# A change to a kernel

A Trainium2 kernel in Tile for eight cores. Each change is traced through the code before it is run; then its result is given, and at the end why.

## The inputs

From the reference program:

~~~python
kernel_name = 'mk_recurrent_d1_jaxref_r4_7fe1a6'
~~~

The reference program's inputs, by name, type and shape, before any split over the cores:

~~~text
L0_attn_u: bfloat16 [8, 1024, 256]
L0_attn_in_proj_w: bfloat16 [1156, 256]
L0_attn_conv_w: bfloat16 [640, 4]
L0_attn_conv_b: bfloat16 [640]
L0_attn_dt_bias: bfloat16 [4]
L0_attn_A_log: bfloat16 [4]
L0_attn_D: bfloat16 [4]
L0_attn_rms_w: bfloat16 [512]
L0_attn_out_w: bfloat16 [256, 512]
L0_ffn_gate_w: bfloat16 [16, 256]
L0_ffn_w_gate: bfloat16 [16, 256, 128]
L0_ffn_w_up: bfloat16 [16, 256, 128]
L0_ffn_w_down: bfloat16 [16, 128, 256]
L0_ffn_ws_gate: bfloat16 [256, 128]
L0_ffn_ws_up: bfloat16 [256, 128]
L0_ffn_ws_down: bfloat16 [128, 256]
~~~

## The kernel

This version passes the check below. Lines that stand in the diff are not repeated here, as marked.

~~~python
import concourse.bass as bass
import concourse.tile as tile
from concourse import mybir
from concourse.libnrt import (
    PhysicalAddress,
    get_dma_mask_from_physical,
    logical_to_physical_core_id,
)
AF = mybir.ActivationFunctionType
OP = mybir.AluOpType
BF = mybir.dt.bfloat16
F32 = mybir.dt.float32
I32 = mybir.dt.int32
U32 = mybir.dt.uint32
AX = mybir.AxisListType
ET = mybir.EngineType
L = 1024
H = 256
# ... lines 19 to 25 stand in the diff
    nc = tc.nc
    out = outs[0]
    u = ins["L0_attn_u"]
    V, S, G, T = nc.vector, nc.scalar, nc.gpsimd, nc.tensor
    order = mybir.DependencyInfo(mybir.DependencyClass.NoSync, mybir.DependencyReason.DATA)
    def after(inst, dep):
        tc.add_manual_dep(inst.ins, dep.ins.name, order, reason="engine order")
    with (
# ... lines 34 to 39 stand in the diff
        def mm():
# ... lines 41 to 72 stand in the diff
            for i, nm in enumerate(("w_gate", "w_up")):
                nc.sync.dma_start(out=W[:, 0:E, i, k * 128 : (k + 1) * 128], in_=ins["L0_ffn_" + nm][:, k * 128 : (k + 1) * 128, :].rearrange("e p m -> p e m"))
        nc.sync.dma_start(out=W[:, 0:E, 2], in_=ins["L0_ffn_w_down"][:].rearrange("e p h -> p e h"))
        ident = cp.tile([128, 128], BF, name="ident")
        tri = cp.tile([128, 128], BF, name="tri")
# ... lines 78 to 98 stand in the diff
            V.bn_stats(out=st[:, c, :], in_=x[:, c, :])
# ... lines 100 to 109 stand in the diff
            for q in range(2):
                ps = tpb()
                for hh in range(2):
                    for c in range(4):
                        T.transpose(ps[:, (hh * 4 + c) * 128 : (hh * 4 + c + 1) * 128], src[:, q * 4 + c, hh * 128 : (hh + 1) * 128], ident[:])
                copy(out=dst[:, :, q * 512 : (q + 1) * 512], in_=ps[:].rearrange("p (a b) -> p a b", a=2))
        gdT = cp.tile([128, 2, 20], BF, name="gdT")
        ps = tpb()
        for hh in range(2):
            T.transpose(ps[:, hh * 20 : hh * 20 + 20], small[:, hh * 128 : (hh + 1) * 128], ident[0:20, 0:20])
        S.copy(out=gdT[:], in_=ps[:, 0:40].rearrange("p (a b) -> p a b", a=2))
        transpose_tokens(x, xT, S.copy)
        WT = cp.tile([128, 2, 1152], BF, name="WT")
        for e0, ne in ((5, 4), (4, 1), (0, 4)):
            ps = tpb()
            for hh in range(2):
                for e in range(ne):
                    T.transpose(ps[:, (hh * ne + e) * 128 : (hh * ne + e + 1) * 128], winp[:, e0 + e, hh * 128 : (hh + 1) * 128], ident[:])
            S.copy(out=WT[:, :, e0 * 128 : (e0 + ne) * 128], in_=ps[:, 0 : 256 * ne].rearrange("p (a b) -> p a b", a=2))
        sgps = mm()
        for hh in range(2):
            T.matmul(sgps[:, 0:16], lhsT=ones[:], rhs=gdT[:, hh, 0:16], start=(hh == 0), stop=(hh == 1))
        sgw = cp.tile([128, E], F32, name="sgw")
        S.copy(out=sgw[:], in_=sgps[:, 0:16])
        lps = mm()
        for c in range(8):
            for hh in range(2):
                T.matmul(lps[:, c * E : (c + 1) * E], lhsT=xT[:, hh, c * 128 : (c + 1) * 128], rhs=gdT[:, hh, 0:16], start=(hh == 0), stop=(hh == 1))
        lg = cp.tile([128, 8, E], F32, name="lg")
        V.tensor_tensor(out=lg[:], in0=sgw[:, None, :].broadcast_to([128, 8, E]), in1=nmean[:, :, None].broadcast_to([128, 8, E]), op=OP.mult)
        V.tensor_tensor(out=lg[:], in0=lg[:], in1=lps[:, 0:128].rearrange("p (c e) -> p c e", c=8), op=OP.add)
        mx = cp.tile([128, 8, 8], F32, name="mx")
        ix = cp.tile([128, 8, 8], U32, name="ix")
        for c in range(8):
            V.max(out=mx[:, c, :], in_=lg[:, c, :])
            V.max_index(out=ix[:, c, :], in_max=mx[:, c, :], in_values=lg[:, c, :])
        ixf = cp.tile([128, 8, 2], F32, name="ixf")
        V.tensor_copy(out=ixf[:], in_=ix[:, :, 0:2])
        oh = cp.tile([128, 2, 8, E], BF, name="oh")
        for k in range(2):
            V.tensor_tensor(out=oh[:, k], in0=ioe[:, None, :].broadcast_to([128, 8, E]), in1=ixf[:, :, k : k + 1].broadcast_to([128, 8, E]), op=OP.is_equal)
        msk = cp.tile([128, 8, E], BF, name="msk")
        V.tensor_tensor(out=msk[:], in0=oh[:, 0], in1=oh[:, 1], op=OP.add)
        rps = mm()
        T.matmul(rps[:, 0:128], lhsT=slt[:], rhs=msk[:].rearrange("p c e -> p (c e)"), start=True, stop=False, skip_group_check=True)
        for c in range(7):
            T.matmul(rps[:, (c + 1) * E : 128].rearrange("p (c e) -> p c e", e=E), lhsT=ones[:], rhs=msk[:, c : c + 1, :].broadcast_to([128, 7 - c, E]), start=False, stop=(c == 6), skip_group_check=True)
        nps = mm()
        for c in range(8):
            T.matmul(nps[:, 0:E], lhsT=ones[:], rhs=msk[:, c, :], start=(c == 0), stop=(c == 7))
        nbi = cp.tile([128, E], I32, name="nbi")
        V.tensor_scalar(out=nbi[:], in0=nps[:, 0:E], scalar1=127.0, scalar2=None, op0=OP.add)
        V.tensor_single_scalar(out=nbi[:], in_=nbi[:], scalar=7, op=OP.arith_shift_right)
        nbf = cp.tile([128, E], F32, name="nbf")
        V.tensor_copy(out=nbf[:], in_=nbi[:])
        one16 = cp.tile([128, E], F32, name="one16")
        V.memset(one16[:], 1.0)
        incl = cp.tile([128, E], F32, name="incl")
        V.tensor_tensor_scan(out=incl[:], data0=one16[:], data1=nbf[:], initial=0.0, op0=OP.mult, op1=OP.add)
        offs = cp.tile([128, E], F32, name="offs")
        V.tensor_tensor(out=offs[:], in0=incl[:], in1=nbf[:], op=OP.subtract)
        V.tensor_scalar(out=offs[:], in0=offs[:], scalar1=128.0, scalar2=None, op0=OP.mult)
        rk = cp.tile([128, 8, E], F32, name="rk")
        V.tensor_tensor(out=rk[:], in0=rps[:, 0:128].rearrange("p (c e) -> p c e", c=8), in1=offs[:, None, :].broadcast_to([128, 8, E]), op=OP.add)
        rk2 = cp.tile([128, 2, 8, E], F32, name="rk2")
        V.tensor_tensor(out=rk2[:], in0=oh[:], in1=rk[:, None].broadcast_to([128, 2, 8, E]), op=OP.mult)
        posf = cp.tile([128, 2, 8], F32, name="posf")
        V.reduce_sum(out=posf[:], in_=rk2[:], axis=AX.X)
        pos = cp.tile([128, 2, 8], I32, name="pos")
        V.tensor_copy(out=pos[:], in_=posf[:])
        cmp = cp.tile([1, 32, E], F32, name="cmp")
        V.tensor_tensor(out=cmp[:], in0=incl[0:1, None, :].broadcast_to([1, 32, E]), in1=iob[:, :, None].broadcast_to([1, 32, E]), op=OP.is_le)
        bxf = cp.tile([1, 32], F32, name="bxf")
        V.reduce_sum(out=bxf[:], in_=cmp[:], axis=AX.X)
        bx = cp.tile([1, 32], I32, name="bx")
        V.tensor_copy(out=bx[:], in_=bxf[:])
        for c in range(8):
            V.tensor_scalar(out=xn[:, c, :], in0=x[:, c, :], scalar1=nmean[:, c : c + 1], scalar2=rstd[:, c : c + 1], op0=OP.add, op1=OP.mult)
        transpose_tokens(xn, xnT, V.tensor_copy)
        dps = mm()
        for c in range(8):
            for hh in range(2):
                T.matmul(dps[:, c * NH : (c + 1) * NH], lhsT=xnT[:, hh, c * 128 : (c + 1) * 128], rhs=gdT[:, hh, 16:20], start=(hh == 0), stop=(hh == 1))
        dtr = cp.tile([128, 8, NH], F32, name="dtr")
        V.tensor_tensor(out=dtr[:], in0=dps[:, 0:32].rearrange("p (c h) -> p c h", c=8), in1=hv[:, None, 0, :].broadcast_to([128, 8, NH]), op=OP.add)
        sp_i = S.activation(dtr[:], dtr[:], AF.Softplus)
        ea = cp.tile([128, NH], F32, name="ea")
# ... lines 197 to 231 stand in the diff
        V.tensor_scalar(out=sg[:], in0=sg[:], scalar1=-87.0, scalar2=None, op0=OP.max)
        last_exp = S.activation(sg[:], sg[:], AF.Exp, scale=-1.0)
        V.tensor_scalar(out=sg[:], in0=sg[:], scalar1=1.0, scalar2=None, op0=OP.add)
        V.reciprocal(out=sg[:], in_=sg[:])
        ssum = cp.tile([128, 8], F32, name="ssum")
        V.tensor_tensor(out=ssum[:], in0=sg[:, :, 0], in1=sg[:, :, 1], op=OP.add)
        V.tensor_scalar(out=ssum[:], in0=ssum[:], scalar1=1e-20, scalar2=None, op0=OP.add)
        V.reciprocal(out=ssum[:], in_=ssum[:])
        rw = cp.tile([128, 8, 2], F32, name="rw")
        V.tensor_tensor(out=rw[:], in0=sg[:], in1=ssum[:, :, None].broadcast_to([128, 8, 2]), op=OP.mult)
# ... lines 242 to 252 stand in the diff
                if c + k > 0:
                    tc.declare_no_dep(i.ins, group="sc", reason="distinct rows")
                tc.add_to_no_dep_group("sc", i.ins)
        _, regs = nc.values_load_multi_w_load_instructions(bx[0:1, 0:NB], engines=[ET.PE], min_val=0, max_val=E, skip_runtime_bounds_check_because="a count over 16 experts")
        def expert_group(b0):
            n = min(4, NB - b0)
            xb = xp.tile([128, 4, H], BF, name="xb")
            nc.sync.dma_start(out=xb[:, 0:n, :], in_=xs[b0 * 128 : (b0 + n) * 128, :].rearrange("(b p) h -> p b h", p=128))
            eob = xp.tile([128, 4, H], BF, name="eob")
            tp = tpb()
            for hh in range(2):
                for b in range(n):
                    T.transpose(tp[:, (hh * 4 + b) * 128 : (hh * 4 + b + 1) * 128], xb[:, b, hh * 128 : (hh + 1) * 128], ident[:])
            xt = wp.tile([128, 2, 4, 128], BF, name="xt")
            V.tensor_copy(out=xt[:, :, 0:n, :], in_=tp[:].rearrange("p (a b i) -> p a b i", a=2, b=4)[:, :, 0:n, :])
            gu = (mm(), mm())
            for b in range(n):
                for w in range(2):
                    for hh in range(2):
                        T.matmul(gu[w][:, b * 128 : (b + 1) * 128], lhsT=W[:, bass.ds(regs[b0 + b], 1), w, hh * 128 : (hh + 1) * 128].rearrange("p o m -> p (o m)"), rhs=xt[:, hh, b, :], start=(hh == 0), stop=(hh == 1))
            a = wp.tile([128, 512], BF, name="a")
            after(S.activation(a[:, 0 : n * 128], gu[0][:, 0 : n * 128], AF.Silu), last_exp)
            am = wp.tile([128, 512], BF, name="am")
            V.tensor_tensor(out=am[:, 0 : n * 128], in0=a[:, 0 : n * 128], in1=gu[1][:, 0 : n * 128], op=OP.mult)
            for b in range(0, n, 2):
                m = min(2, n - b)
                o = mm()
                for j in range(m):
# ... lines 281 to 295 stand in the diff
        CT0 = cp.tile([128, L], BF, name="CT0")
        G.memset(CT0[64:128, :], 0.0)
        ash = cp.tile([128, L], BF, name="ash")
        def project(q):
            sl = slice(q * 512, (q + 1) * 512)
            for e in (4, 0, 1, 2, 3):
# ... lines 302 to 308 stand in the diff
                after(S.activation(xc[:, e, sl], ps[:], AF.Silu, bias=cbT[:, e : e + 1]), last_exp)
            nc.sync.dma_start(out=CT0[0:64, sl], in_=xc[64:128, 4, sl])
            for h in range(NH):
                ps = mm()
                for hh in range(2):
                    T.matmul(ps[:], lhsT=WT[:, hh, h * 128 : (h + 1) * 128], rhs=xnT[:, hh, sl], start=(hh == 0), stop=(hh == 1))
                after(S.activation(zt[:, h, sl], ps[:], AF.Tanh, scale=0.5), last_exp)
        def shared(q):
            sl = slice(q * 512, (q + 1) * 512)
            gu = (mm(), mm())
            for w in range(2):
                for hh in range(2):
                    T.matmul(gu[w][:], lhsT=W[:, E, w, hh * 128 : (hh + 1) * 128], rhs=xnT[:, hh, sl], start=(hh == 0), stop=(hh == 1))
            a = wp.tile([128, 512], BF, name="a")
            after(S.activation(a[:], gu[0][:], AF.Silu), last_exp)
            V.tensor_tensor(out=ash[:, sl], in0=a[:], in1=gu[1][:], op=OP.mult)
        s_all = cp.tile([128, 8, H], BF, name="s_all")
        rr = cp.tile([128, 8], F32, name="rr")
# ... lines 327 to 349 stand in the diff
            yp = mm()
            for h in range(NH):
                o = yp[:, h * 128 : (h + 1) * 128]
# ... lines 353 to 410 stand in the diff
                    lg0 = arm.logical
                    base = lg0 - lg0 % 8
                    phys = [logical_to_physical_core_id(base + r, arm.node_id_4, trn_type="TRN2") for r in range(8)]
                    masks = [get_dma_mask_from_physical(phys[r], phys[0]) for r in range(8)]
                    if lg0 % 8 == 0:
# ... lines 416 to 424 stand in the diff
~~~

## The check

Each version is built for the chip and then run in the instruction-level simulator with its race detector on. The run must end, and the outputs must be finite and agree with the reference within bounds. A version can fail by a data race, a semaphore race, a deadlock, NaN or inf, wrong values, a read of memory that it has not written, or a refusal by the build. The simulator fills memory that was never written with NaN and refuses most reads of bytes that still belong to an earlier tile. Tile gives a tile its slot at its first write; tiles of one tag take their slots in the order in which the code first writes them, while other ready work may be reordered; a deadlock over slots is found when the kernel is built.

## Change 1, to the kernel above

~~~diff
--- before.py
+++ after.py
@@ -19,7 +19,7 @@
 NH = 4
 E = 16
 NB = 31
-PIECES = [(0, 3), (3, 6), (6, 8)]
+PIECES = [(0, 2), (2, 4), (4, 6), (6, 8)]
 def input_shard_spec():
     return {"L0_attn_u": (("core_a", "core_b", "hbm"), None, None)}
 def kernel(tc, ins, outs):
@@ -34,6 +34,8 @@
         tc.tile_pool(name="const", bufs=1) as cp,
         tc.tile_pool(name="work", bufs=2) as wp,
         tc.tile_pool(name="xp", bufs=3) as xp,
+        tc.tile_pool(name="rp", bufs=1) as rp,
+        tc.tile_pool(name="xbp", bufs=3) as xbp,
         tc.tile_pool(name="ps", bufs=6, space=bass.MemoryType.PSUM) as pp,
         tc.tile_pool(name="pst", bufs=2, space=bass.MemoryType.PSUM) as pt,
     ):
@@ -41,32 +43,32 @@
             return pp.tile([128, 512], F32, name="mm")
         def tpb():
             return pt.tile([128, 1024], BF, name="tpb")
+        wi = ins["L0_attn_in_proj_w"]
         x = cp.tile([128, 8, H], BF, name="x")
+        small = cp.tile([20, H], BF, name="small")
+        cw = cp.tile([128, 5, 4], BF, name="cw")
+        hv = cp.tile([128, 3, NH], BF, name="hv")
+        winp = cp.tile([128, 9, H], BF, name="winp")
+        cbT = cp.tile([128, 5], BF, name="cbT")
+        ow = cp.tile([128, 2, 512], BF, name="ow")
+        rmsw = cp.tile([128, 4], BF, name="rmsw")
+        W = cp.tile([128, E + 1, 3, 256], BF, name="W")
         for c in range(0, 8, 2):
-            nc.sync.dma_start(
+            (nc.sync, nc.scalar)[c // 2 % 2].dma_start(
                 out=x[:, c : c + 2, :],
                 in_=u[0, c * 128 : (c + 2) * 128, :].rearrange("(c p) h -> p c h", p=128),
             )
-        wi = ins["L0_attn_in_proj_w"]
-        small = cp.tile([20, H], BF, name="small")
         nc.scalar.dma_start(out=small[0:16, :], in_=ins["L0_ffn_gate_w"][:, :])
-        nc.scalar.dma_start(out=small[16:20, :], in_=wi[1152:1156, :])
-        cw = cp.tile([128, 5, 4], BF, name="cw")
+        nc.sync.dma_start(out=small[16:20, :], in_=wi[1152:1156, :])
         nc.scalar.dma_start(out=cw[:], in_=ins["L0_attn_conv_w"][:, :].rearrange("(e p) k -> p e k", p=128))
-        hv = cp.tile([128, 3, NH], BF, name="hv")
-        nc.scalar.dma_start(out=hv[:, 0, :], in_=ins["L0_attn_dt_bias"][:].partition_broadcast(128))
-        nc.scalar.dma_start(out=hv[:, 1, :], in_=ins["L0_attn_A_log"][:].partition_broadcast(128))
-        nc.scalar.dma_start(out=hv[:, 2, :], in_=ins["L0_attn_D"][:].partition_broadcast(128))
-        winp = cp.tile([128, 9, H], BF, name="winp")
-        nc.sync.dma_start(out=winp[:], in_=wi[0:1152, :].rearrange("(e p) h -> p e h", p=128))
-        cbT = cp.tile([128, 5], BF, name="cbT")
+        nc.sync.dma_start(out=winp[:, 4:9, :], in_=wi[512:1152, :].rearrange("(e p) h -> p e h", p=128))
+        nc.sync.dma_start(out=winp[:, 0:4, :], in_=wi[0:512, :].rearrange("(e p) h -> p e h", p=128))
+        for i, nm in enumerate(("dt_bias", "A_log", "D")):
+            nc.sync.dma_start(out=hv[:, i, :], in_=ins["L0_attn_" + nm][:].partition_broadcast(128))
         nc.sync.dma_start(out=cbT[:], in_=ins["L0_attn_conv_b"][:].rearrange("(e p) -> p e", p=128))
-        ow = cp.tile([128, 2, 512], BF, name="ow")
+        nc.sync.dma_start(out=rmsw[:], in_=ins["L0_attn_rms_w"][:].rearrange("(c p) -> p c", p=128))
         nc.sync.dma_start(out=ow[:], in_=ins["L0_attn_out_w"][:, :].rearrange("(o p) c -> p o c", p=128))
-        rmsw = cp.tile([128, 4], BF, name="rmsw")
-        nc.sync.dma_start(out=rmsw[:], in_=ins["L0_attn_rms_w"][:].rearrange("(c p) -> p c", p=128))
-        W = cp.tile([128, E + 1, 3, 256], BF, name="W")
-        for i, (nm, sh) in enumerate((("w_gate", "ws_gate"), ("w_up", "ws_up"))):
+        for i, sh in enumerate(("ws_gate", "ws_up")):
             nc.sync.dma_start(out=W[:, E, i].rearrange("p (k m) -> p k m", k=2), in_=ins["L0_ffn_" + sh][:, :].rearrange("(k p) m -> p k m", p=128))
         nc.sync.dma_start(out=W[:, E, 2], in_=ins["L0_ffn_ws_down"][:, :])
         for k in range(2):
@@ -78,21 +80,33 @@
         ustr = cp.tile([128, 128], BF, name="ustr")
         slt = cp.tile([128, 128], BF, name="slt")
         ones = cp.tile([128, 128], BF, name="ones")
+        nones = cp.tile([128, 128], BF, name="nones")
         V.memset(ones[:], 1.0)
+        V.memset(nones[:], -1.0)
         G.affine_select(out=ident[:], in_=ones[:], pattern=[[-1, 128]], compare_op=OP.is_equal, fill=0.0, base=0, channel_multiplier=1)
+        ioe = cp.tile([128, E], F32, name="ioe")
+        G.iota(ioe[:], pattern=[[1, E]], base=0, channel_multiplier=0, allow_small_or_imprecise_dtypes=True)
+        iob = cp.tile([1, 32], F32, name="iob")
+        G.iota(iob[:], pattern=[[1, 32]], base=0, channel_multiplier=0, allow_small_or_imprecise_dtypes=True)
+        G.affine_select(out=slt[:], in_=ones[:], pattern=[[1, 128]], compare_op=OP.is_gt, fill=0.0, base=0, channel_multiplier=-1)
         G.affine_select(out=tri[:], in_=ones[:], pattern=[[1, 128]], compare_op=OP.is_ge, fill=0.0, base=0, channel_multiplier=-1)
         G.affine_select(out=ustr[:], in_=ones[:], pattern=[[-1, 128]], compare_op=OP.is_gt, fill=0.0, base=0, channel_multiplier=1)
-        G.affine_select(out=slt[:], in_=ones[:], pattern=[[1, 128]], compare_op=OP.is_gt, fill=0.0, base=0, channel_multiplier=-1)
+        nbig = cp.tile([128, 128], BF, name="nbig")
+        V.tensor_scalar(out=nbig[:], in0=ident[:], scalar1=-32768.0, scalar2=None, op0=OP.mult)
+        hm = cp.tile([128, 8], F32, name="hm")
+        V.memset(hm[:], -0.5)
+        eps5 = cp.tile([128, 1], F32, name="eps5")
+        V.memset(eps5[:], 1e-5)
+        m32 = cp.tile([128, 32], BF, name="m32")
+        V.memset(m32[:], 0.0)
+        for part in range(3):
+            G.affine_select(out=m32[part * 32 : part * 32 + 32, :], in_=nones[part * 32 : part * 32 + 32, 0:32], pattern=[[-1, 32]], compare_op=OP.is_equal, fill=0.0, base=0, channel_multiplier=1)
+        maskn = rp.tile([128, 4096], BF, name="r8b")
+        G.tensor_copy(out=maskn[:].rearrange("p (a i) -> p a i", i=128), in_=m32[:, :, None].broadcast_to([128, 32, 128]))
         dg = cp.tile([128, 20, 128], BF, name="dg")
         G.affine_select(out=dg[:], in_=cw[:].rearrange("p e k -> p (e k)")[:, :, None].broadcast_to([128, 20, 128]), pattern=[[0, 20], [-1, 128]], compare_op=OP.is_equal, fill=0.0, base=0, channel_multiplier=1)
         DI = cp.tile([128, NH, 128], BF, name="DI")
         G.affine_select(out=DI[:], in_=hv[:, 2, :, None].broadcast_to([128, NH, 128]), pattern=[[0, NH], [-1, 128]], compare_op=OP.is_equal, fill=0.0, base=0, channel_multiplier=1)
-        ioe = cp.tile([128, E], F32, name="ioe")
-        G.iota(ioe[:], pattern=[[1, E]], base=0, channel_multiplier=0, allow_small_or_imprecise_dtypes=True)
-        iob = cp.tile([1, 32], F32, name="iob")
-        G.iota(iob[:], pattern=[[1, 32]], base=0, channel_multiplier=0, allow_small_or_imprecise_dtypes=True)
-        hm = cp.tile([128, 8], F32, name="hm")
-        V.memset(hm[:], -0.5)
         st = cp.tile([128, 8, 6], F32, name="st")
         mv = cp.tile([128, 8, 2], F32, name="mv")
         for c in range(8):
@@ -100,10 +114,10 @@
             V.bn_aggr(out=mv[:, c, :], in_=st[:, c, :])
         rstd = cp.tile([128, 8], F32, name="rstd")
         nmean = cp.tile([128, 8], F32, name="nmean")
-        V.tensor_scalar(out=rstd[:], in0=mv[:, :, 1], scalar1=1e-5, scalar2=None, op0=OP.add)
-        G.tensor_tensor(out=rstd[:], in0=rstd[:], in1=hm[:], op=OP.pow)
+        S.activation(rstd[:], mv[:, :, 1], AF.Sqrt, bias=eps5[:])
+        V.reciprocal(out=rstd[:], in_=rstd[:])
         V.tensor_scalar(out=nmean[:], in0=mv[:, :, 0], scalar1=-1.0, scalar2=None, op0=OP.mult)
-        xT = cp.tile([128, 2, L], BF, name="xT")
+        xT = rp.tile([128, 2048], BF, name="r4")[:].rearrange("p (a b) -> p a b", a=2)
         xn = cp.tile([128, 8, H], BF, name="xn")
         xnT = cp.tile([128, 2, L], BF, name="xnT")
         def transpose_tokens(src, dst, copy):
@@ -197,35 +211,42 @@
         after(S.activation(ea[:], hv[:, 1, :], AF.Exp), sp_i)
         dta = cp.tile([128, 8, NH], F32, name="dta")
         V.tensor_tensor(out=dta[:], in0=dtr[:], in1=ea[:, None, :].broadcast_to([128, 8, NH]), op=OP.mult)
-        V.tensor_scalar(out=dta[:], in0=dta[:], scalar1=-1.0, scalar2=-1e4, op0=OP.mult, op1=OP.max)
-        dap = cp.tile([128, 2, 8, NH], BF, name="dap")
-        V.tensor_copy(out=dap[:, 0], in_=dta[:])
-        V.tensor_tensor(out=dap[:, 1], in0=dta[:], in1=dap[:, 0], op=OP.subtract)
+        V.tensor_scalar(out=dta[:], in0=dta[:], scalar1=-1.0, scalar2=-110.0, op0=OP.mult, op1=OP.max)
+        dap = cp.tile([128, 2, 3, 32], BF, name="dap")
+        V.tensor_copy(out=dap[:, 0], in_=dta[:].rearrange("p c h -> p (c h)")[:, None, :].broadcast_to([128, 3, 32]))
+        V.tensor_tensor(out=dap[:, 1], in0=dta[:].rearrange("p c h -> p (c h)")[:, None, :].broadcast_to([128, 3, 32]), in1=dap[:, 0], op=OP.subtract)
+        ctp = mm()
+        for part in range(2):
+            T.matmul(ctp[0:96, 0:128], lhsT=dap[:, part].rearrange("p a b -> p (a b)"), rhs=tri[:], start=(part == 0), stop=(part == 1))
         cps = mm()
-        for i, w in enumerate((tri, ustr, ones)):
+        for i, w in enumerate((ustr, ones)):
             for part in range(2):
-                T.matmul(cps[:, i * 32 : (i + 1) * 32], lhsT=w[:], rhs=dap[:, part].rearrange("p c h -> p (c h)"), start=(part == 0), stop=(part == 1))
-        dec = cp.tile([128, 3, 8, NH], F32, name="dec")
-        S.activation(dec[:].rearrange("p a c h -> p (a c h)"), cps[:, 0:96], AF.Exp)
-        ecb16 = cp.tile([128, 32], BF, name="ecb16")
-        V.tensor_copy(out=ecb16[:], in_=dec[:, 0].rearrange("p c h -> p (c h)"))
-        ps = tpb()
-        T.transpose(ps[0:32, 0:128], ecb16[:], ident[:])
+                T.matmul(cps[:, i * 32 : (i + 1) * 32], lhsT=w[:], rhs=dap[:, part, 0], start=(part == 0), stop=(part == 1))
+        R = cp.tile([128, 128], BF, name="R")
+        V.memset(R[96:128, :], 0.0)
+        r1 = cp.tile([96, 128], F32, name="r1")
+        V.tensor_copy(out=R[0:96, :], in_=ctp[0:96, 0:128])
+        V.tensor_tensor(out=r1[:], in0=ctp[0:96, 0:128], in1=R[0:96, :], op=OP.subtract)
+        for p0 in (32, 64):
+            V.tensor_copy(out=R[p0 : p0 + 32, :], in_=r1[p0 : p0 + 32, :])
+        V.tensor_tensor(out=R[64:96, :], in0=r1[64:96, :], in1=R[64:96, :], op=OP.subtract)
+        Rm = rp.tile([128, 4096], BF, name="r8a")
+        Lm = cp.tile([128, 8, NH, 128], BF, name="Lm")
+        for q in range(2):
+            V.tensor_tensor(out=Rm[:, q * 2048 : (q + 1) * 2048].rearrange("p (a i) -> p a i", i=128), in0=maskn[:, q * 2048 : (q + 1) * 2048].rearrange("p (a i) -> p a i", i=128), in1=R[:, None, :].broadcast_to([128, 16, 128]), op=OP.mult)
+        dec = cp.tile([128, 2, 8, NH], F32, name="dec")
+        S.activation(dec[:].rearrange("p a c h -> p (a c h)"), cps[:, 0:64], AF.Exp)
         ecT = cp.tile([32, 128], BF, name="ecT")
-        V.tensor_copy(out=ecT[:], in_=ps[0:32, 0:128])
+        S.activation(ecT[:], ctp[0:32, 0:128], AF.Exp)
         ecd = nc.dram_tensor("ecd", [32, 128], BF)
         nc.sync.dma_start(out=ecd[:, :], in_=ecT[:])
         ecb = cp.tile([128, 8, NH, 128], BF, name="ecb")
         nc.sync.dma_start(out=ecb[:].rearrange("p c h i -> p (c h i)"), in_=ecd[:, :].flatten().partition_broadcast(128))
-        Lm = cp.tile([128, 8, NH, 128], BF, name="Lm")
-        last_exp = None
-        for c in range(8):
-            ts = wp.tile([128, 2, NH, 128], BF, name="ts")
-            for part in range(2):
-                G.affine_select(out=ts[:, part], in_=dap[:, part, c, :, None].broadcast_to([128, NH, 128]), pattern=[[0, NH], [1, 128]], compare_op=OP.is_ge, fill=0.0, base=0, channel_multiplier=-1)
+        for c in range(8):
             ps = mm()
-            for part in range(2):
-                T.matmul(ps[:], lhsT=ustr[:], rhs=ts[:, part].rearrange("p h i -> p (h i)"), start=(part == 0), stop=(part == 1))
+            T.matmul(ps[:], lhsT=nones[:], rhs=Rm[:, c * 512 : (c + 1) * 512], start=True, stop=False)
+            T.matmul(ps[:], lhsT=R[:], rhs=maskn[:, c * 512 : (c + 1) * 512], start=False, stop=False)
+            T.matmul(ps[:].rearrange("p (h i) -> p h i", h=NH), lhsT=nbig[:], rhs=ustr[:, None, :].broadcast_to([128, NH, 128]), start=False, stop=True)
             last_exp = S.activation(Lm[:, c].rearrange("p h i -> p (h i)"), ps[:], AF.Exp)
         sg = cp.tile([128, 8, 2], F32, name="sg")
         V.tensor_tensor(out=sg[:], in0=mx[:, :, 0:2], in1=rstd[:, :, None].broadcast_to([128, 8, 2]), op=OP.mult)
@@ -242,11 +263,6 @@
         V.tensor_scalar(out=rw[:], in0=rw[:], scalar1=2.5, scalar2=None, op0=OP.mult)
         xs = nc.dram_tensor("xs", [NB * 128, H], BF)
         eo = nc.dram_tensor("eo", [NB * 128, H], BF)
-        zz = cp.tile([128, H], BF, name="zz")
-        V.memset(zz[:].bitcast(U32), 0)
-        for b in range(0, NB, 8):
-            n = min(8, NB - b)
-            nc.sync.dma_start(out=xs[b * 128 : (b + n) * 128, :].rearrange("(b p) h -> p b h", p=128), in_=zz[:, None, :].broadcast_to([128, n, H]))
         for c in range(8):
             for k in range(2):
                 i = G.indirect_dma_start(out=xs[:, :], out_offset=bass.IndirectOffsetOnAxis(ap=pos[:, k, c : c + 1], axis=0), in_=xn[:, c, :], in_offset=None)
@@ -281,15 +297,13 @@
                     T.matmul(o[:, j * H : (j + 1) * H], lhsT=am[:, (b + j) * 128 : (b + j + 1) * 128], rhs=W[:, bass.ds(regs[b0 + b + j], 1), 2, :].rearrange("p o m -> p (o m)"), start=True, stop=True)
                 S.copy(out=eob[:, b : b + m, :].rearrange("p a b -> p (a b)"), in_=o[:, 0 : m * H])
             nc.sync.dma_start(out=eo[b0 * 128 : (b0 + n) * 128, :].rearrange("(b p) h -> p b h", p=128), in_=eob[:, 0:n, :])
-        for b0 in range(0, NB, 4):
-            expert_group(b0)
         owT = cp.tile([128, 4, H], BF, name="owT")
         ps = tpb()
         for ct in range(4):
             for o in range(2):
                 T.transpose(ps[:, (ct * 2 + o) * 128 : (ct * 2 + o + 1) * 128], ow[:, o, ct * 128 : (ct + 1) * 128], ident[:])
         V.tensor_tensor(out=owT[:], in0=ps[:].rearrange("p (a b) -> p a b", a=4), in1=rmsw[:, :, None].broadcast_to([128, 4, H]), op=OP.mult)
-        zt = cp.tile([128, NH, L], BF, name="zt")
+        zt = rp.tile([128, 4096], BF, name="r8b")[:].rearrange("p (h i) -> p h i", h=NH)
         pj = cp.tile([128, 5, L + 3], BF, name="pj")
         xc = cp.tile([128, 5, L], BF, name="xc")
         G.memset(pj[:, :, 0:3], 0.0)
@@ -302,7 +316,7 @@
                 ps = mm()
                 for hh in range(2):
                     T.matmul(ps[:], lhsT=WT[:, hh, 512 + e * 128 : 640 + e * 128], rhs=xnT[:, hh, sl], start=(hh == 0), stop=(hh == 1))
-                V.tensor_copy(out=pj[:, e, 3 + q * 512 : 3 + (q + 1) * 512], in_=ps[:])
+                (S.copy if e % 2 else V.tensor_copy)(out=pj[:, e, 3 + q * 512 : 3 + (q + 1) * 512], in_=ps[:])
                 ps = mm()
                 for k in range(4):
                     T.matmul(ps[:], lhsT=dg[:, e * 4 + k, :], rhs=pj[:, e, q * 512 + k : q * 512 + k + 512], start=(k == 0), stop=(k == 3))
@@ -327,23 +341,39 @@
         BwZ, Ss = [], []
         for i in range(2):
             BwZ.append(cp.tile([128, NH, 128], BF, name=f"BwZ{i}"))
+            G.memset(BwZ[i][:, :, 0:64], 0.0)
+        for i in range(7):
             Ss.append(cp.tile([128, NH, 128], BF, name=f"S{i}"))
-            G.memset(BwZ[i][:, :, 0:64], 0.0)
-        state = [None]
-        def scan(c):
-            Sst = state[0]
+        XBs = {}
+        def state(c):
             sl = slice(c * 128, (c + 1) * 128)
             ps = tpb()
             for e in range(5):
                 T.transpose(ps[:, e * 128 : (e + 1) * 128], xc[:, e, sl], ident[:])
-            XB = wp.tile([128, 5, 128], BF, name="XB")
+            XB = xbp.tile([128, 5, 128], BF, name="XB")
+            XBs[c] = XB
             V.tensor_copy(out=XB[:].rearrange("p a b -> p (a b)"), in_=ps[:, 0:640])
+            if c == 7:
+                return
+            bw = BwZ[c % 2]
+            G.tensor_tensor(out=bw[:, :, 64:128], in0=XB[:, 4, None, 0:64].broadcast_to([128, NH, 64]), in1=dec[:, 0, c, :, None].broadcast_to([128, NH, 64]), op=OP.mult)
+            sp = mm()
+            for h in range(NH):
+                T.matmul(sp[:, h * 128 : (h + 1) * 128], lhsT=bw[:, h, :], rhs=XB[:, h, :], start=True, stop=True)
+            if c == 0:
+                V.tensor_copy(out=Ss[c][:].rearrange("p a b -> p (a b)"), in_=sp[:])
+            else:
+                for h in range(NH):
+                    V.scalar_tensor_tensor(out=Ss[c][:, h, :], in0=Ss[c - 1][:, h, :], scalar=dec[:, 1, c, h : h + 1], in1=sp[:, h * 128 : (h + 1) * 128], op0=OP.mult, op1=OP.add)
+        def output(c):
+            XB = XBs[c]
+            sl = slice(c * 128, (c + 1) * 128)
             cb = mm()
             T.matmul(cb[:, 0:128], lhsT=xc[:, 4, sl], rhs=CT0[:, sl], start=True, stop=True)
-            CBm = wp.tile([128, 128], BF, name="CBm")
-            V.tensor_tensor(out=CBm[:], in0=cb[:, 0:128], in1=tri[:], op=OP.mult)
+            CB = wp.tile([128, 128], BF, name="CB")
+            S.copy(out=CB[:], in_=cb[:, 0:128])
             M = wp.tile([128, NH, 128], BF, name="M")
-            V.tensor_tensor(out=M[:], in0=Lm[:, c], in1=CBm[:, None, :].broadcast_to([128, NH, 128]), op=OP.mult)
+            V.tensor_tensor(out=M[:], in0=Lm[:, c], in1=CB[:, None, :].broadcast_to([128, NH, 128]), op=OP.mult)
             if c > 0:
                 CeT = wp.tile([128, NH, 128], BF, name="CeT")
                 V.tensor_tensor(out=CeT[:], in0=ecb[:, c], in1=xc[:, 4, None, sl].broadcast_to([128, NH, 128]), op=OP.mult)
@@ -353,58 +383,50 @@
                 T.matmul(o, lhsT=XB[:, h, :], rhs=DI[:, h, :], start=True, stop=False)
                 T.matmul(o, lhsT=XB[:, h, :], rhs=M[:, h, :], start=False, stop=(c == 0))
                 if c > 0:
-                    T.matmul(o, lhsT=Sst[:, h, :], rhs=CeT[:, h, :], start=False, stop=True)
-            if c < 7:
-                bw = BwZ[c % 2]
-                G.tensor_tensor(out=bw[:, :, 64:128], in0=XB[:, 4, None, 0:64].broadcast_to([128, NH, 64]), in1=dec[:, 1, c, :, None].broadcast_to([128, NH, 64]), op=OP.mult)
-                sp = mm()
-                for h in range(NH):
-                    T.matmul(sp[:, h * 128 : (h + 1) * 128], lhsT=bw[:, h, :], rhs=XB[:, h, :], start=True, stop=True)
-                Sn = Ss[c % 2]
-                if c == 0:
-                    V.tensor_copy(out=Sn[:].rearrange("p a b -> p (a b)"), in_=sp[:])
-                else:
-                    for h in range(NH):
-                        V.scalar_tensor_tensor(out=Sn[:, h, :], in0=Sst[:, h, :], scalar=dec[:, 2, c, h : h + 1], in1=sp[:, h * 128 : (h + 1) * 128], op0=OP.mult, op1=OP.add)
-                state[0] = Sn
+                    T.matmul(o, lhsT=Ss[c - 1][:, h, :], rhs=CeT[:, h, :], start=False, stop=True)
             yg = wp.tile([128, NH, 128], BF, name="yg")
             V.scalar_tensor_tensor(out=yg[:], in0=zt[:, :, sl], scalar=1.0, in1=yp[:].rearrange("p (h i) -> p h i", h=NH), op0=OP.add, op1=OP.mult)
             y2 = wp.tile([128, NH, 128], BF, name="y2")
             S.activation(y2[:].rearrange("p h i -> p (h i)"), yp[:], AF.Square)
             so = mm()
             for h in range(NH):
+                T.matmul(so[:, H : H + 1], lhsT=y2[:, h, :], rhs=ones[:, 0:1], start=(h == 0), stop=(h == 3))
+            for h in range(NH):
                 T.matmul(so[:, 0:H], lhsT=yg[:, h, :], rhs=owT[:, h, :], start=(h == 0), stop=(h == 3))
-            for h in range(NH):
-                T.matmul(so[:, H : H + 1], lhsT=y2[:, h, :], rhs=ones[:, 0:1], start=(h == 0), stop=(h == 3))
             V.tensor_scalar(out=rr[:, c : c + 1], in0=so[:, H : H + 1], scalar1=4.0 / 512, scalar2=4e-5, op0=OP.mult, op1=OP.add)
             G.tensor_tensor(out=rr[:, c : c + 1], in0=rr[:, c : c + 1], in1=hm[:, c : c + 1], op=OP.pow)
             S.activation(s_all[:, c, :], so[:, 0:H], AF.Copy, scale=rr[:, c : c + 1])
         project(0)
-        for c in range(4):
-            scan(c)
         project(1)
-        for c in range(4, 8):
-            scan(c)
         shared(0)
         shared(1)
+        for b0 in range(0, NB, 4):
+            expert_group(b0)
+        state(0)
+        for c in range(8):
+            if c < 7:
+                state(c + 1)
+            output(c)
+        dw = cp.tile([128, 16, 128], BF, name="dw")
+        G.affine_select(out=dw[:], in_=rw[:].rearrange("p c k -> p (c k)")[:, :, None].broadcast_to([128, 16, 128]), pattern=[[0, 16], [-1, 128]], compare_op=OP.is_equal, fill=0.0, base=0, channel_multiplier=1)
+        mineall = rp.tile([128, 2048], BF, name="r4")[:].rearrange("p (c h) -> p c h", h=H)
         pcs = []
         for i, (a, b) in enumerate(PIECES):
             n = b - a
-            pcs.append((cp.tile([128, n, H], BF, name=f"mine{i}"), cp.tile([128, 7, n * H], BF, name=f"every{i}")))
-        ye = cp.tile([128, 8, 2, H], BF, name="ye")
+            pcs.append((mineall[:, a:b, :], cp.tile([128, 7, n * H], BF, name=f"every{i}")))
+        ye = rp.tile([128, 4096], BF, name="r8a")[:].rearrange("p (c k h) -> p c k h", c=8, k=2)
         with tc.collective(replica_groups=[list(range(8))], shared_outs=[p[1][:] for p in pcs], sems=len(PIECES)) as cc:
             for i, (a, b) in enumerate(PIECES):
                 mine, every = pcs[i]
                 for c in range(a, b):
                     for k in range(2):
                         G.indirect_dma_start(out=ye[:, c, k, :], out_offset=None, in_=eo[:, :], in_offset=bass.IndirectOffsetOnAxis(ap=pos[:, k, c : c + 1], axis=0))
-                    sh = mm()
-                    T.matmul(sh[:, 0:H], lhsT=ash[:, c * 128 : (c + 1) * 128], rhs=W[:, E, 2, :], start=True, stop=True)
-                    f = wp.tile([128, H], F32, name="f")
-                    V.scalar_tensor_tensor(out=f[:], in0=ye[:, c, 0, :], scalar=rw[:, c, 0:1], in1=sh[:, 0:H], op0=OP.mult, op1=OP.add)
-                    V.scalar_tensor_tensor(out=f[:], in0=ye[:, c, 1, :], scalar=rw[:, c, 1:2], in1=f[:], op0=OP.mult, op1=OP.add)
-                    gg = wp.tile([128, H], F32, name="gg")
-                    S.activation(gg[:], f[:], AF.Silu)
+                    f = mm()
+                    T.matmul(f[:, 0:H], lhsT=dw[:, 2 * c, :], rhs=ye[:, c, 0, :], start=True, stop=False)
+                    T.matmul(f[:, 0:H], lhsT=dw[:, 2 * c + 1, :], rhs=ye[:, c, 1, :], start=False, stop=False)
+                    T.matmul(f[:, 0:H], lhsT=ash[:, c * 128 : (c + 1) * 128], rhs=W[:, E, 2, :], start=False, stop=True)
+                    gg = wp.tile([128, H], BF, name="gg")
+                    S.activation(gg[:], f[:, 0:H], AF.Silu)
                     V.tensor_tensor(out=gg[:], in0=gg[:], in1=s_all[:, c, :], op=OP.mult)
                     V.tensor_tensor(out=mine[:, c - a, :], in0=gg[:], in1=x[:, c, :], op=OP.add)
                 for arm in tc.SwitchCoreId([ET.Pool, ET.SP], n=128):
@@ -416,9 +438,9 @@
                         if i == 0:
                             cc.wait_entry_barrier(synchronizes=[p[1][:] for p in pcs])
                         cc.wait_inc(cc.sems[i], sum(bin(m).count("1") for m in masks[1:]), acquire=[every[:]])
-                        nc.sync.dma_start(out=out[0, a * 128 : b * 128, :].rearrange("(c p) h -> p c h", p=128), in_=mine[:])
+                        nc.sync.dma_start(out=out[0, a * 128 : b * 128, :].rearrange("(c p) h -> p c h", p=128), in_=mine)
                         for r in range(1, 8):
                             nc.sync.dma_start(out=out[r, a * 128 : b * 128, :].rearrange("(c p) h -> p c h", p=128), in_=every[:, r - 1, :].rearrange("p (c h) -> p c h", h=H))
                     else:
                         pa = PhysicalAddress.from_phys(phys[0])
-                        cc.remote_dma(every[:, lg0 % 8 - 1, :], mine[:].rearrange("p c h -> p (c h)"), remote_sem=cc.sems[i], pid=pa.pnc, routing_id=pa.rid, dma_engine_mask=masks[lg0 % 8])
+                        cc.remote_dma(every[:, lg0 % 8 - 1, :], mine.rearrange("p c h -> p (c h)"), remote_sem=cc.sems[i], pid=pa.pnc, routing_id=pa.rid, dma_engine_mask=masks[lg0 % 8])
~~~

### Trace

1. Hunks in order.
 - `PIECES`: three pieces become four of two chunks.
 - Pools: new `rp` (bufs=1) and `xbp` (bufs=3).
 - Loads: reordered over two queues, with `winp` in two parts.
 - Constants: new `nones`, `nbig`, `eps5`, `m32` and `maskn` (tag `r8b`).
 - `rstd`: Sqrt plus reciprocal; `xT` moves to tag `r4`.
 - Decay: `dap` is [128,2,3,32], with new `ctp`, `R`, `r1` and `Rm` (tag `r8a`); `dec` has two planes and `Lm` comes from three matmuls.
 - `zz` and its DMAs into `xs` are removed.
 - The expert loop moves after `project` and `shared`; `zt` takes tag `r8b`.
 - `scan` splits into `state` and `output`, with seven `Ss`.
 - Combine: `dw` matmuls, `mineall` (tag `r4`), `ye` (tag `r8a`).

2. Loads. `winp[:, 4:9, :]` comes from rows 512 to 1151 (5·128 = 640) and `winp[:, 0:4, :]` from rows 0 to 511, so all nine blocks are written. `small[0:16]` and `small[16:20]` cover 20 rows. `hv` planes 0, 1, 2 are still dt_bias, A_log, D, as the later reads expect.

3. Cumulative sums. `ctp[0:96, 0:128]` uses lhsT [128,96] and `rhs=tri[:]`, where tri is 1 for i >= p. Row a therefore holds the prefix sum at i, repeated in three 32-row blocks. `R[0:96]` takes the bf16 high part and `r1` the remainder. Rows 32:64 keep bf16(r1), and rows 64:96 become r1 minus that. Rows 96:128 are memset. Every row of `R` is written before `R[:, None, :]` is read. The starts are 0, 32, 64 and 96, and each instruction that reads two tensors has at most one in PSUM.

4. Mask and `Lm`. `m32` is zeroed, then each of three 32-row blocks gets -1 on its diagonal; this presumes that affine_select counts channels from the slice's first partition, which the Trainium skill does not say. Then `maskn[p, a, i]` is -1 for p%32 == a and p < 96.
 - `nones` against `Rm` gives +cum_i.
 - `R` against `maskn` gives -cum_j.
 - `nbig` against `ustr` gives -32768 where j > i.
 With the clamp at -110, cum_i - cum_j for j > i is at most 14080, so the exponent stays below -18000 and exp gives 0. For j <= i it is nonpositive up to rounding. For c = 0, 3 and 7 the column slices start at 0, 1536 and 3584 of 4096. Dropping the `tri` mask from `CB` is covered by these zeros.

5. `dec`. The loop `(ustr, ones)` fills planes 0 and 1 from `cps[:, 0:64]`. `state` reads `dec[:, 0, c` for the suffix decay and `dec[:, 1, c` for the whole-chunk decay. The renumbering is consistent.

6. Shared slots. Could `rp` with one buffer deadlock?
 - `r8b`: `maskn` is last read by the `Lm` matmuls; `zt` is first written by Tanh in `project`.
 - `r8a`: `Rm` is last read there too; `ye` is first written by the final gathers.
 - `r4`: `xT` ends at `lps`; `mineall` is first written in the combine.
 No earlier tile waits for a later one, so there is no cycle.

7. Scan split. Order: state(0), state(1), output(0), state(2), output(1), …, state(7), output(6), output(7). At most two `XB` are live in three slots. output(c) reads `Ss[c - 1]`, written by state(c-1); c = 7 reads `Ss[6]`, which state(6) writes, and state(7) returns early. `BwZ[c % 2]` columns 0:64 are zeroed once and 64:128 rewritten. In `so`, the column-H group finishes before the second group's start clears the bank's bits; the Trainium skill's PSUM page says that clearing touches bits and not data, so column H survives.

8. Space, per partition.
 - Inputs and `W`: 37458.
 - `ident` through `DI`: 8228.
 - Statistics, `xn` and `xnT`: 8512.
 - `gdT` and `WT`: 4688.
 - Routing: 6208.
 - Decay and weights: 18480.
 - `owT`, `pj`, `xc`, `CT0`, `ash`, `s_all`, `rr`, `BwZ`, `Ss`, `dw`: 44094.
 - `every`: 4·7168 = 28672.
 - `const` sum: 156340.
 `rp` adds 8192+8192+4096 = 20480, `work` 2·8960 = 17920, `xp` 12288 and `xbp` 3840. The total is 210868 bytes, about 211008 when rounded to 32 bytes per tile. The SBUF page gives about 208 KiB usable, 212992 bytes. It fits by about 2 KB.

9. PSUM: 6 + 2 one-bank slots are unchanged, and `output` holds `cb`, `yp` and `so` with one `sp` beside them.

10. `xs`. Who writes the rows that the experts read? The removed lines wrote zeros to all of them:
 `nc.sync.dma_start(out=xs[b * 128 : (b + n) * 128, :]...in_=zz...`
 What remains is `G.indirect_dma_start(out=xs[:, :], ... in_=xn[:, c, :]`, for 8 chunks and 2 choices of 128 rows: 2048 rows at most. `xs` has 31·128 = 3968 rows, so at least 1920 are never written, whatever the routing.

11. Are they read? `expert_group` runs for b0 = 0, 4, …, 28, and each trip loads `xs[b0 * 128 : (b0 + n) * 128, :]` whole. The last trip has n = 3 and reads rows 3584 to 3967. No count limits the read to filled rows. With the blocks packed from 0, a tail of unwritten rows is certain, and every partly filled block has a gap too.

12. Could those rows be harmless? Each token is its own column of `gu`, and the gather of `eo` takes only rows in `pos`, so by that reasoning padding results are discarded. The read still happens: the DMA copies never-written DRAM, NaN in the simulator, into `xb`. `T.transpose` with `ident` and then Silu consume it. If the simulator forms the transpose as products with the identity, NaN times 0 also spreads to real tokens of a partly filled block. Discarding `eo` rows does not undo the read.

13. Combine. `dw[:, 2 * c + k]` is the diagonal of `rw[:, c, k]`, matching the flattening of (c k). The three matmuls form one group in a fresh bank. `mineall[:, a:b, :]` is contiguous for the remote DMA, `every` has 2·256 columns per sender, and `sems=len(PIECES)` becomes 4. Nothing disagrees here.

14. Weighing. The arithmetic, slots and space close. The one fault is the missing fill of `xs`, met on every schedule at expert loads that reach padding rows. The forecast is a read of never-written memory; the same read may instead be reported as NaN on the way. The uncertainty is whether the simulator objects to NaN confined to discarded rows.

Verdict before the run: it reads memory that it has not written, or goes out of bounds (chance of passing: 27 in 100).

### Result

The version produced NaN or inf.

~~~text
concourse.bass_interp.WorkerFailure: Worker process crashed during simulation: 1 (exit code 1), 2 (exit code 1), 3 (exit code 1), 4 (exit code 1), 5 (exit code 1), 6 (exit code 1), 7 (exit code 1), 8 (exit code 1)
Worker 1 raised bass_rust.NonfiniteError: xs has 59904 nan elements, 45.703125%
(The other workers' errors are in this exception's `raised`, and on stderr.)
~~~

## Trying a fix

Steps 10 and 11 found it. The percentage gives 131072 elements, one four-block load of 512 × 256 from `xs`; 59904 NaN elements are 234 rows no scatter wrote. A repair can define padding rows before the scatters; restoring `zz` does, whatever the routing.

~~~diff
--- before.py
+++ after.py
@@ -264,4 +264,9 @@
         xs = nc.dram_tensor("xs", [NB * 128, H], BF)
         eo = nc.dram_tensor("eo", [NB * 128, H], BF)
+        zz = cp.tile([128, H], BF, name="zz")
+        V.memset(zz[:].bitcast(U32), 0)
+        for b in range(0, NB, 8):
+            n = min(8, NB - b)
+            nc.sync.dma_start(out=xs[b * 128 : (b + n) * 128, :].rearrange("(b p) h -> p b h", p=128), in_=zz[:, None, :].broadcast_to([128, n, H]))
         for c in range(8):
             for k in range(2):
~~~

The four fills cover 8 + 8 + 8 + 7 = 31 blocks, all 3968 rows, and stand before the scatters, which wait for them as in the first kernel. `zz` adds 512 bytes per partition: about 211520 of about 212,800. The main risk is a fault that the crash hid: the three-row-block mask behind `Lm`, the reused `rp` slots or the four-piece collective. These were recounted without a contradiction, so passing is likely. Chance of passing: 82 in 100.

The patched version passed the check.

The run confirms that the fill over 31 blocks cures the fault and that the mask, the `rp` slots and the four pieces pass with it; the patched version was not run on a chip. No run tested those hunks alone, and the space total stays a count by hand. The patch gives up one part of the change, the removal of `zz` and its four DMAs, and 512 bytes per partition. The fill could also stand beside the first loads.

## Why change 1 failed

The rule that decides the case comes from the check's statement and the message: unwritten DRAM holds NaN, and a `dma_start` load in bf16 that meets it fails, even where its results are dropped. Before the change, the zero fill over all 31 blocks gave every row of `xs` a value ahead of the scatters.

On a chip the padding rows would hold whatever DRAM held, and the gather drops their results.

The trace in hindsight. The cause was reached, but the forecast called it a read of never-written memory, whereas the run reported NaN; step 14 gave NaN as the alternative. Steps 10 and 11 decided it, and they hold.

Recounted and confirmed: step 8's 210868 bytes, step 4's bound of 14080, step 11's rows 3584 to 3967.

The result settles step 14's doubt: NaN in discarded rows is refused. The message names `xs` itself, so step 12's spread through the transpose was not needed and stays untested. Step 4's channel count in `affine_select` rested on a presumption; the patched version keeps that line and passes. No second fault showed.

To carry over. When a change removes the initial fill of a DRAM scratch buffer that is scattered into and then loaded in whole blocks, compare the rows the remaining writers cover with the rows the loads read, even if the padding results are discarded.
